# A change to a kernel

A Trainium2 kernel in Tile for eight cores. Each change is traced through the code before it is run; then its result is given, and at the end why.

## The inputs

From the reference program:

~~~python
kernel_name = 'mk_prb_d1_jaxref_r8_1775c2'
~~~

The reference program's inputs, by name, type and shape, before any split over the cores:

~~~text
L0_attn_hidden_states: bfloat16 [8, 256, 128]
L0_attn_Wq: bfloat16 [128, 128]
L0_attn_Wf: bfloat16 [128, 128]
L0_attn_Wi: bfloat16 [128, 128]
L0_attn_g_weight: bfloat16 [128]
L0_attn_Wo: bfloat16 [128, 128]
L0_ffn_centroids: bfloat16 [8, 128]
L0_ffn_Wp: bfloat16 [128, 128]
L0_ffn_bp: bfloat16 [128]
L0_ffn_W1: bfloat16 [8, 128, 512]
L0_ffn_b1: bfloat16 [8, 512]
L0_ffn_W2: bfloat16 [8, 512, 128]
L0_ffn_b2: bfloat16 [8, 128]
~~~

## The kernel

This version passes the check below.

~~~python
import concourse.bass as bass
import concourse.tile as tile
from concourse import mybir
from concourse.libnrt import (
    PhysicalAddress,
    get_dma_mask_from_physical,
    logical_to_physical_core_id,
)
F32 = mybir.dt.float32
F16 = mybir.dt.float16
BF16 = mybir.dt.bfloat16
U32 = mybir.dt.uint32
ALU = mybir.AluOpType
ACT = mybir.ActivationFunctionType
ENG = mybir.EngineType
H = 8
DK = 16
D = 128
T = 256
E = 8
F = 512
PE_BIAS = (0, 1, 2, 3)
def input_shard_spec():
    return {"L0_attn_hidden_states": (("core_a", "core_b", "hbm"), None, None)}
def kernel(tc: tile.TileContext, ins: dict, outs: list) -> None:
    nc = tc.nc
    out = outs[0]
    x_d = ins["L0_attn_hidden_states"]
    V, S, P, PE, SP = nc.vector, nc.scalar, nc.gpsimd, nc.tensor, nc.sync
    with (
        tc.sbuf_pool(name="const", bufs=1) as cp,
        tc.sbuf_pool(name="work", bufs=1) as wp,
        tc.psum_pool(name="ph", bufs=2) as php,
        tc.psum_pool(name="py", bufs=2) as pyp,
        tc.psum_pool(name="pd", bufs=2) as pdp,
        tc.psum_pool(name="po", bufs=1) as pop,
        tc.psum_pool(name="pr", bufs=1) as prp,
        tc.manual_schedule(engines={ENG.PE, ENG.Activation, ENG.DVE, ENG.Pool, ENG.SP}),
    ):
        x = cp.tile([128, 2, D], BF16, name="x")
        wf = cp.tile([D, D], BF16, name="wf")
        wq = cp.tile([D, D], BF16, name="wq")
        wi = cp.tile([D, D], BF16, name="wi")
        wo = cp.tile([D, D], BF16, name="wo")
        wpj = cp.tile([D, D], BF16, name="wpj")
        gw = cp.tile([D, 1], BF16, name="gw")
        bp = cp.tile([D, 1], BF16, name="bp")
        cen = cp.tile([128, D], BF16, name="cen")
        b1r = cp.tile([128, F], BF16, name="b1r")
        b1c = cp.tile([128, E, 4], BF16, name="b1c")
        b2 = cp.tile([128, 2, D], BF16, name="b2")
        w1 = cp.tile([D, E, F], BF16, name="w1")
        w2 = cp.tile([128, E, 4, D], BF16, name="w2")
        land = cp.tile([128, 8, 2 * D], BF16, name="land")
        onesf = cp.tile([128, 128], F32, name="onesf")
        onesb = cp.tile([128, 1], BF16, name="onesb")
        identf = cp.tile([128, 128], F32, name="identf")
        identb = cp.tile([128, 128], BF16, name="identb")
        iden16 = cp.tile([128, 128], F16, name="iden16")
        bo = cp.tile([128, H], BF16, name="bo")
        bow = cp.tile([128, H, DK], BF16, name="bow")
        zb = cp.tile([128, 144], BF16, name="zb")
        pwn = cp.tile([128, 2], F32, name="pwn")
        pwh = cp.tile([128, 4], F32, name="pwh")
        epst = cp.tile([128, 1], F32, name="epst")
        iot = cp.tile([128, E], U32, name="iot")
        xT = cp.tile([D, T + 1], F16, name="xT")
        dx = cp.tile([D, T], F16, name="dx")
        wie = cp.tile([D, DK, H, DK], BF16, name="wie")
        dum = cp.tile([128, 512], BF16, name="dum")
        scr = cp.tile([128, 2], F32, name="scr")
        combp = wp.tile([128, 128], F32, name="combp")
        w1v = ins["L0_ffn_W1"].rearrange("e d f -> d e f")
        w2v = ins["L0_ffn_W2"].rearrange("e (p j) d -> p e j d", j=4)
        SP.dma_start(out=x[:], in_=x_d[0].rearrange("(p i) d -> p i d", i=2))
        S.dma_start(out=wf[:], in_=ins["L0_attn_Wf"][:, :])
        SP.dma_start(out=wi[:], in_=ins["L0_attn_Wi"][:, :])
        S.dma_start(out=wq[:], in_=ins["L0_attn_Wq"][:, :])
        V.memset(dum[:].bitcast(U32), 0)
        V.memset(epst[:], 1e-5)
        V.memset(cen[:].bitcast(U32), 0)
        V.memset(b1r[:].bitcast(U32), 0)
        V.memset(xT[:, 0:1], 0.0)
        V.memset(land[:].bitcast(F32), 0.0)
        V.memset(onesb[:], 1.0)
        SP.dma_start(out=cen[0:E, :], in_=ins["L0_ffn_centroids"][:, :])
        SP.dma_start(out=wpj[:], in_=ins["L0_ffn_Wp"][:, :])
        SP.dma_start(out=bp[:], in_=ins["L0_ffn_bp"][:].rearrange("(p o) -> p o", o=1))
        SP.dma_start(out=w1[:, 0:1], in_=w1v[:, 0:1])
        SP.dma_start(out=b1r[0:E, :], in_=ins["L0_ffn_b1"][:, :])
        SP.dma_start(out=w2[:, 0:1], in_=w2v[:, 0:1])
        SP.dma_start(out=w1[:, 1:3], in_=w1v[:, 1:3])
        SP.dma_start(out=w2[:, 1:3], in_=w2v[:, 1:3])
        SP.dma_start(out=w1[:, 3:5], in_=w1v[:, 3:5])
        SP.dma_start(out=b1c[:], in_=ins["L0_ffn_b1"].rearrange("e (p j) -> p e j", j=4))
        SP.dma_start(out=w2[:, 3:5], in_=w2v[:, 3:5])
        SP.dma_start(out=gw[:], in_=ins["L0_attn_g_weight"][:].rearrange("(p o) -> p o", o=1))
        SP.dma_start(out=w1[:, 5:8], in_=w1v[:, 5:8])
        SP.dma_start(out=wo[:], in_=ins["L0_attn_Wo"][:, :])
        SP.dma_start(out=w2[:, 5:8], in_=w2v[:, 5:8])
        P.memset(onesf[:], 1.0)
        P.affine_select(out=identf[:], in_=onesf[:], pattern=[[-1, 128]], compare_op=ALU.is_equal,
                        fill=0.0, base=0, channel_multiplier=1)
        P.tensor_copy(iden16[:], identf[:])
        P.tensor_copy(identb[:], identf[:])
        P.memset(pwn[:], -0.5)
        P.memset(pwh[:], 0.5)
        P.memset(zb[:], 0.0)
        P.memset(bo[:], 0.125)
        P.affine_select(out=bo[:], in_=bo[:], pattern=[[-DK, H]], compare_op=ALU.is_ge,
                        fill=0.0, base=0, channel_multiplier=1)
        P.affine_select(out=bo[:], in_=bo[:], pattern=[[DK, H]], compare_op=ALU.is_ge,
                        fill=0.0, base=DK - 1, channel_multiplier=-1)
        P.iota(iot[:], pattern=[[1, E]], base=0, channel_multiplier=0)
        P.memset(b2[:].bitcast(U32), 0)
        P.memset(combp[:], 0.0)
        for i in range(2):
            SP.dma_start(out=b2[8 * i : 8 * i + 8, i], in_=ins["L0_ffn_b2"][:, :])
        S.activation(scr[:, 0:1], epst[:], ACT.Sqrt)
        warm = php.tile([128, 512], F32, name="warm", tag="h")
        for _ in range(8):
            PE.matmul(warm[:], lhsT=dum[:, 0:128], rhs=dum[:], start=True, stop=True)
        cj = wp.tile([128, D], F16, name="cj")
        cs = wp.tile([128, 1], F32, name="cs")
        cm_ = wp.tile([128, 1], F32, name="cm_")
        ci = wp.tile([128, 1], F32, name="ci")
        csq = wp.tile([128, D], BF16, name="csq")
        S.activation(csq[:], cen[:], ACT.Square, accum_out=cs[:])
        P.tensor_scalar(cm_[:], cs[:], 1e-14, None, op0=ALU.max)
        P.tensor_tensor(ci[:], cm_[:], pwn[:, 0:1], op=ALU.pow)
        P.tensor_scalar(ci[:], ci[:], 0.95, 1.0, op0=ALU.mult, op1=ALU.min)
        wiv = wi[:].rearrange("d (h j) -> d j h", j=DK)
        def widen(c, eng):
            dst = wie[:, 4 * c : 4 * c + 4]
            src = wiv[:, 4 * c : 4 * c + 4].unsqueeze(3).to_broadcast([D, 4, H, DK])
            if eng is S:
                S.activation(dst, src, ACT.Copy)
            else:
                eng.tensor_copy(dst, src)
        widen(0, P)
        st = wp.tile([128, 2, 6], F32, name="st")
        mv = wp.tile([128, 2, 2], F32, name="mv")
        for i in range(2):
            V.bn_stats(out=st[:, i], in_=x[:, i])
        for i in range(2):
            V.bn_aggr(out=mv[:, i], in_=st[:, i])
        sd = wp.tile([128, 2], F32, name="sd")
        rstd = wp.tile([128, 2], F32, name="rstd")
        S.activation(sd[:], mv[:, :, 1], ACT.Sqrt, bias=epst[:])
        S.activation(scr[:, 1:2], epst[:], ACT.Gelu)
        V.reciprocal(rstd[:], sd[:])
        xn = wp.tile([128, 2, D], F16, name="xn")
        for i in range(2):
            V.tensor_scalar(xn[:, i], x[:, i], mv[:, i, 0:1], rstd[:, i : i + 1],
                            op0=ALU.subtract, op1=ALU.mult)
        xtp = pop.tile([D, 2, 128], F16, name="xtp", tag="o")
        for i in range(2):
            PE.transpose(xtp[:, i], xn[:, i], iden16[:])
        xTt = xT[:, 1 : T + 1]
        V.tensor_copy(xT[:, 1 : T + 1 : 2], xtp[:, 0])
        S.activation(xT[:, 2 : T + 1 : 2], xtp[:, 1], ACT.Copy)
        widen(1, S)
        fps = pdp.tile([128, T], F32, name="fps", tag="d")
        PE.matmul(fps[:], lhsT=wf[:], rhs=xTt, start=True, stop=True)
        V.tensor_tensor(dx[:], xT[:, 0:T], xTt, op=ALU.subtract)
        xp = pyp.tile([D, T], F32, name="xp", tag="y")
        PE.matmul(xp[:], lhsT=wpj[:], rhs=xTt, start=True, stop=True)
        qps = pyp.tile([128, T], F32, name="qps", tag="y")
        PE.matmul(qps[:], lhsT=wq[:], rhs=xTt, start=True, stop=True)
        tf = wp.tile([128, T], F32, name="tf")
        a = wp.tile([128, T], F32, name="a")
        tq = wp.tile([128, T], F32, name="tq")
        q = wp.tile([128, T], BF16, name="q")
        bpf = wp.tile([D, 1], F32, name="bpf")
        xps = wp.tile([D, T], F16, name="xps")
        xpq = wp.tile([D, T], BF16, name="xpq")
        V.tensor_copy(bpf[:], bp[:])
        S.activation(tf[:], fps[:], ACT.Tanh, scale=0.5)
        S.activation(xps[:], xp[:], ACT.Identity, bias=bpf[:])
        S.activation(xpq[:], xp[:], ACT.Square, bias=bpf[:])
        S.activation(tq[:], qps[:], ACT.Tanh, scale=0.5)
        V.tensor_scalar(a[:], tf[:], 0.5, 0.5, op0=ALU.mult, op1=ALU.add)
        P.tensor_scalar(cj[:], cen[:], ci[:], None, op0=ALU.mult)
        P.tensor_copy(zb[:, 15:143:DK], bo[:])
        P.tensor_copy(bow[:], bo[:].unsqueeze(2).to_broadcast([128, H, DK]))
        widen(2, P)
        widen(3, P)
        dtiles = {}
        def dpair(j2):
            dps = pdp.tile([128, 2, T], F32, name="dps", tag="d")
            for jj in range(2):
                PE.matmul(dps[:, jj], lhsT=wie[:, 2 * j2 + jj].rearrange("d h k -> d (h k)"), rhs=dx[:],
                          start=True, stop=True)
            dtiles[j2] = dps
        us = wp.tile([128, DK, T], BF16, name="us")
        qus = wp.tile([128, DK, T], BF16, name="qus")
        def scan(j):
            V.tensor_tensor_scan(us[:, j], dtiles[j // 2][:, j % 2], a[:], 0.0, op0=ALU.add, op1=ALU.mult)
        def qmul(j, eng, n=1):
            if n == 1:
                eng.tensor_tensor(qus[:, j], us[:, j], q[:], op=ALU.mult)
            else:
                eng.tensor_tensor(qus[:, j : j + n], us[:, j : j + n],
                                  q[:].unsqueeze(1).to_broadcast([128, n, T]), op=ALU.mult)
        hps_of = {}
        hs = wp.tile([128, 2 * E, 2, T], BF16, name="hs")
        def mm1(n):
            e, h2 = divmod(n, 2)
            hps = php.tile([128, 2, T], F32, name="hps", tag="h")
            for k in range(2):
                j = 2 * h2 + k
                if e in PE_BIAS:
                    PE.matmul(hps[:, k], lhsT=b1r[:, j::4], rhs=identb[:, e : e + 1].to_broadcast([128, T]),
                              start=True, stop=False)
                PE.matmul(hps[:, k], lhsT=w1[:, e, j::4], rhs=xTt, start=e not in PE_BIAS, stop=True)
            hps_of[n] = hps
        def gelu(n):
            e, h2 = divmod(n, 2)
            if e in PE_BIAS:
                S.activation(hs[:, n], hps_of[n][:], ACT.Gelu)
            else:
                for k in range(2):
                    S.activation(hs[:, n, k], hps_of[n][:, k], ACT.Gelu,
                                 bias=b1f[:, e, 2 * h2 + k : 2 * h2 + k + 1])
        yps = {}
        def mm2(n):
            e, h2 = divmod(n, 2)
            g = e // 2
            if n % 4 == 0:
                yps[g] = pyp.tile([128, 2, 2, D], F32, name="yps", tag="y")
            for i in range(2):
                for k in range(2):
                    PE.matmul(yps[g][:, e % 2, i], lhsT=hs[:, n, k, i::2], rhs=w2[:, e, 2 * h2 + k],
                              start=(n % 4 == 0 and i == 0 and k == 0),
                              stop=(n % 4 == 3 and i == 1 and k == 1), skip_group_check=True)
        def red(j):
            PE.matmul(ops[:], lhsT=zb[:, 15 - j : 143 - j], rhs=qus[:, j], start=False, stop=(j == DK - 1),
                      skip_group_check=True)
        yc = wp.tile([128, E // 2, 2, 2, D], BF16, name="yc")
        def combine(g, eng):
            if eng is S:
                for e2 in range(2):
                    for i in range(2):
                        S.activation(yc[:, g, e2, i], yps[g][:, e2, i], ACT.Copy,
                                     scale=comb[:, i, 2 * g + e2 : 2 * g + e2 + 1])
            else:
                eng.tensor_tensor(yc[:, g], yps[g][:],
                                  comb[:, :, 2 * g : 2 * g + 2].rearrange("p i e -> p e i").unsqueeze(3)
                                  .to_broadcast([128, 2, 2, D]), op=ALU.mult)
        def gather(g):
            for e2 in range(2):
                PE.matmul(rest_ps[:].rearrange("p i d -> p (i d)"), lhsT=identb[:],
                          rhs=yc[:, g, e2].rearrange("p i d -> p (i d)"), start=False,
                          stop=(g == 3 and e2 == 1), skip_group_check=True)
        rt = wp.tile([128, 2, 9], F32, name="rt")
        ss = wp.tile([128, 2], F32, name="ss")
        sm = wp.tile([128, 2], F32, name="sm")
        xn2 = wp.tile([128, 2], F32, name="xn2")
        omx = wp.tile([128, 2], F32, name="omx")
        cn2 = wp.tile([128, E], F32, name="cn2")
        omc = wp.tile([128, E], F32, name="omc")
        base = wp.tile([128, 2, E], F32, name="base")
        df = wp.tile([128, 2, E], F32, name="df")
        dn = wp.tile([128, 2, E], F32, name="dn")
        na = wp.tile([128, 2, E], F32, name="na")
        mx = wp.tile([128, 2, 8], F32, name="mx")
        mi = wp.tile([128, 2, 8], U32, name="mi")
        ar = wp.tile([128, 2, 2], F32, name="ar")
        zm = wp.tile([128, 2, 2], F32, name="zm")
        z = wp.tile([128, 2, 2], F32, name="z")
        rc = wp.tile([128, 2], F32, name="rc")
        tw = wp.tile([128, 2, 2], F32, name="tw")
        cm = wp.tile([128, 2, 2, E], F32, name="cm")
        comb = combp[:, 0:16].rearrange("p (i e) -> p i e", i=2)
        cT = wp.tile([D, E], F16, name="cT")
        b1f = wp.tile([128, E, 4], F32, name="b1f")
        gwf = wp.tile([D, 1], F32, name="gwf")
        wog = wp.tile([D, D], BF16, name="wog")
        qv = wp.tile([128, T], BF16, name="qv")
        dpair(0)
        mm1(0)
        ctp = prp.tile([D, 128], F16, name="ctp", tag="r")
        PE.transpose(ctp[:], cj[:], iden16[:])
        S.activation(cT[:], ctp[:, 0:E], ACT.Copy)
        rps = prp.tile([128, 3, 16], F32, name="rps", tag="r")
        PE.matmul(rps[:, 2, 0:8], lhsT=cs[:].to_broadcast([128, 128]), rhs=identf[:, 0:8], start=True, stop=True)
        for i in range(2):
            PE.matmul(rps[:, i, 0:1], lhsT=xpq[:, i::2], rhs=onesb[:], start=True, stop=True)
        for i in range(2):
            PE.matmul(rps[:, i, 1:9], lhsT=xps[:, i::2], rhs=cT[:], start=True, stop=True)
        scan(0)
        gelu(0)
        mm1(1)
        V.tensor_copy(rt[:], rps[:, 0:2, 0:9])
        V.tensor_scalar(cn2[:], rps[:, 2, 0:8], 0.9025, None, op0=ALU.min)
        P.tensor_scalar(ss[:], rt[:, :, 0], 1e-14, None, op0=ALU.max)
        P.tensor_tensor(sm[:], ss[:], pwn[:], op=ALU.pow)
        dpair(1)
        scan(1)
        gelu(1)
        V.scalar_tensor_tensor(q[:], in0=tq[:], scalar=1.0, in1=qps[:], op0=ALU.add, op1=ALU.mult)
        V.tensor_scalar(omc[:], cn2[:], -1.0, 1.0, op0=ALU.mult, op1=ALU.add)
        P.tensor_scalar(xn2[:], ss[:], 0.9025, None, op0=ALU.min)
        P.tensor_scalar(omx[:], xn2[:], -1.0, 1.0, op0=ALU.mult, op1=ALU.add)
        P.tensor_scalar(sm[:], sm[:], -1.9, -2.0, op0=ALU.mult, op1=ALU.max)
        for i in range(2):
            P.tensor_scalar(base[:, i], cn2[:], xn2[:, i : i + 1], None, op0=ALU.add)
        for i in range(2):
            P.tensor_scalar(dn[:, i], omc[:], omx[:, i : i + 1], 1e-7, op0=ALU.mult, op1=ALU.add)
        P.tensor_tensor(df[:], rt[:, :, 1:9], sm[:].unsqueeze(2).to_broadcast([128, 2, E]), op=ALU.mult)
        P.tensor_tensor(df[:], df[:], base[:], op=ALU.add)
        V.reciprocal(dn[:], dn[:])
        P.tensor_tensor(df[:], df[:], dn[:], op=ALU.mult)
        P.tensor_scalar(na[:], df[:], 5e-8, -2.0, op0=ALU.max, op1=ALU.mult)
        mm1(2)
        mm2(0)
        scan(2)
        gelu(2)
        vq = pop.tile([128, 2, T], F32, name="vq", tag="o")
        PE.matmul(vq[:, 0], lhsT=wi[:], rhs=xTt, start=True, stop=True)
        PE.matmul(vq[:, 1], lhsT=bow[:].rearrange("p h k -> p (h k)"), rhs=q[:], start=True, stop=True)
        vsb = wp.tile([128, T], F32, name="vsb")
        dpair(2)
        mm1(3)
        mm2(1)
        S.activation(vsb[:], vq[:, 0], ACT.Copy)
        scan(3)
        gelu(3)
        V.tensor_tensor(qv[:], vq[:, 1], vsb[:], op=ALU.mult)
        mm1(4)
        mm2(2)
        ops = pop.tile([128, T], F32, name="ops", tag="o")
        scan(4)
        gelu(4)
        rest_ps = prp.tile([128, 2, D], F32, name="rest_ps", tag="r")
        PE.matmul(rest_ps[:].rearrange("p i d -> p (i d)"), lhsT=identb[:], rhs=x[:].rearrange("p i d -> p (i d)"),
                  start=True, stop=False, skip_group_check=True)
        dpair(3)
        mm1(5)
        mm2(3)
        PE.matmul(ops[:], lhsT=identb[:], rhs=qv[:], start=True, stop=False, skip_group_check=True)
        scan(5)
        gelu(5)
        V.tensor_copy(b1f[:], b1c[:])
        mm1(6)
        mm2(4)
        scan(6)
        gelu(6)
        for i in range(2):
            V.max(out=mx[:, i], in_=na[:, i])
        mm1(7)
        dpair(4)
        mm2(5)
        scan(7)
        V.tensor_scalar(ar[:], mx[:, :, 0:2], -1.0, 1.0, op0=ALU.mult, op1=ALU.add)
        V.scalar_tensor_tensor(zm[:], in0=mx[:, :, 0:2], scalar=-2.0, in1=mx[:, :, 0:2], op0=ALU.add, op1=ALU.mult)
        for i in range(2):
            V.max_index(out=mi[:, i], in_max=mx[:, i], in_values=na[:, i])
        gelu(7)
        qmul(0, P)
        P.tensor_tensor(z[:], zm[:], pwh[:].rearrange("p (a b) -> p a b", a=2), op=ALU.pow)
        P.tensor_tensor(z[:], z[:], ar[:], op=ALU.add)
        scan(8)
        V.tensor_tensor(cm[:], iot[:].unsqueeze(1).unsqueeze(1).to_broadcast([128, 2, 2, E]),
                        mi[:, :, 0:2].unsqueeze(3).to_broadcast([128, 2, 2, E]), op=ALU.is_equal)
        V.reciprocal(rc[:], z[:, :, 1])
        V.tensor_tensor(rc[:], rc[:], z[:, :, 0], op=ALU.mult)
        V.tensor_scalar(tw[:, :, 0], rc[:], 1.0, None, op0=ALU.add)
        V.reciprocal(tw[:, :, 0], tw[:, :, 0])
        V.tensor_tensor(tw[:, :, 1], rc[:], tw[:, :, 0], op=ALU.mult)
        P.tensor_tensor(cm[:], cm[:], tw[:].unsqueeze(3).to_broadcast([128, 2, 2, E]), op=ALU.mult)
        P.tensor_tensor(comb, cm[:, :, 0], cm[:, :, 1], op=ALU.add)
        mm1(8)
        mm2(6)
        red(0)
        gelu(8)
        V.tensor_copy(gwf[:], gw[:])
        qmul(1, P)
        mm1(9)
        dpair(5)
        mm2(7)
        red(1)
        scan(9)
        gelu(9)
        qmul(2, P)
        S.activation(wog[:], wo[:], ACT.Copy, scale=gwf[:])
        mm1(10)
        scan(10)
        gelu(10)
        qmul(3, P)
        mm1(11)
        dpair(6)
        scan(11)
        gelu(11)
        qmul(4, P)
        mm1(12)
        red(2)
        scan(12)
        gelu(12)
        qmul(5, P)
        cbp = php.tile([128, 128], F32, name="cbp", tag="h")
        PE.transpose(cbp[:], combp[:], identf[:])
        cbT = wp.tile([128, 128], BF16, name="cbT")
        S.activation(cbT[:], cbp[:], ACT.Copy)
        combine(0, V)
        mm1(13)
        dpair(7)
        red(3)
        mm2(8)
        scan(13)
        gelu(13)
        qmul(6, P)
        for i in range(2):
            PE.matmul(rest_ps[:, i], lhsT=cbT[:], rhs=b2[:, i], start=False, stop=False, skip_group_check=True)
        combine(1, V)
        mm1(14)
        mm2(9)
        red(4)
        gather(0)
        scan(14)
        gelu(14)
        qmul(7, P)
        mm1(15)
        mm2(10)
        mm2(11)
        red(5)
        gather(1)
        scan(15)
        gelu(15)
        S.activation(scr[:, 0:1], epst[:], ACT.Sqrt)
        qmul(8, P)
        mm2(12)
        mm2(13)
        red(6)
        qmul(14, V, 2)
        qmul(9, P)
        combine(2, V)
        qmul(12, V, 2)
        mm2(14)
        mm2(15)
        red(7)
        red(8)
        qmul(10, V, 2)
        red(14)
        red(12)
        red(13)
        red(9)
        red(10)
        red(11)
        red(15)
        gather(2)
        osb = wp.tile([128, T], BF16, name="osb")
        osq = wp.tile([128, T], BF16, name="osq")
        V.tensor_copy(osb[:], ops[:])
        S.activation(osq[:], ops[:], ACT.Square)
        combine(3, V)
        gather(3)
        os2 = php.tile([128, 2], F32, name="os2", tag="h")
        for i in range(2):
            PE.matmul(os2[:, i : i + 1], lhsT=osq[:, i::2], rhs=onesb[:], start=True, stop=True)
        rs = wp.tile([128, 2], F32, name="rs")
        S.activation(rs[:], os2[:], ACT.Sqrt, scale=1.0 / D, bias=epst[:])
        aps = pdp.tile([128, 2, D], F32, name="aps", tag="d")
        for i in range(2):
            PE.matmul(aps[:, i], lhsT=osb[:, i::2], rhs=wog[:], start=True, stop=True)
        rest = wp.tile([128, 2, D], F32, name="rest")
        S.activation(rest[:], rest_ps[:], ACT.Copy)
        V.reciprocal(rs[:], rs[:])
        mine = wp.tile([128, 2, D], BF16, name="mine")
        for i in range(2):
            V.scalar_tensor_tensor(mine[:, i], in0=aps[:, i], scalar=rs[:, i : i + 1], in1=rest[:, i],
                                   op0=ALU.mult, op1=ALU.add)
        outv = out.rearrange("r (p i) d -> p r (i d)", i=2)
        mine_f = mine[:].rearrange("p i d -> p (i d)")
        SP.dma_start(out=outv[:, 0], in_=mine_f)
        with tc.collective(replica_groups=[list(range(8))], shared_outs=[land[:]], sems=1) as cc:
            for arm in tc.SwitchCoreId([mybir.EngineType.Pool]):
                rank = arm.logical % 8
                base = arm.logical - rank
                root = logical_to_physical_core_id(base, arm.node_id_4, trn_type="TRN2")
                phys = int(arm) % 128
                if rank == 0:
                    total = 0
                    for r in range(1, 8):
                        src = logical_to_physical_core_id(base + r, arm.node_id_4, trn_type="TRN2")
                        total += bin(get_dma_mask_from_physical(src, root)).count("1")
                    cc.wait_entry_barrier(synchronizes=[land[:]])
                    cc.wait_inc(cc.sems[0], total, acquire=[land[:]])
                else:
                    pa = PhysicalAddress.from_phys(root, node_id=arm.node_id_4)
                    cc.remote_dma(land[:, rank, :], mine_f, remote_sem=cc.sems[0], pid=pa.pnc,
                                  routing_id=pa.rid, dma_engine_mask=get_dma_mask_from_physical(phys, root))
        SP.dma_start(out=outv[:, 1:8], in_=land[:, 1:8])
~~~

## The check

Each version is built for the chip and then run in the instruction-level simulator with its race detector on. The run must end, and the outputs must be finite and agree with the reference within bounds. A version can fail by a data race, a semaphore race, a deadlock, NaN or inf, wrong values, a read of memory that it has not written, or a refusal by the build. The simulator fills memory that was never written with NaN and refuses most reads of bytes that still belong to an earlier tile. Tile gives a tile its slot at its first write; tiles of one tag take their slots in the order in which the code first writes them, while other ready work may be reordered; a deadlock over slots is found when the kernel is built.

## Change 1, to the kernel above

~~~diff
--- before.py
+++ after.py
@@ -32,9 +32,8 @@
         tc.sbuf_pool(name="work", bufs=1) as wp,
         tc.psum_pool(name="ph", bufs=2) as php,
         tc.psum_pool(name="py", bufs=2) as pyp,
-        tc.psum_pool(name="pd", bufs=2) as pdp,
+        tc.psum_pool(name="pd", bufs=3) as pdp,
         tc.psum_pool(name="po", bufs=1) as pop,
-        tc.psum_pool(name="pr", bufs=1) as prp,
         tc.manual_schedule(engines={ENG.PE, ENG.Activation, ENG.DVE, ENG.Pool, ENG.SP}),
     ):
         x = cp.tile([128, 2, D], BF16, name="x")
@@ -73,18 +72,18 @@
         w1v = ins["L0_ffn_W1"].rearrange("e d f -> d e f")
         w2v = ins["L0_ffn_W2"].rearrange("e (p j) d -> p e j d", j=4)
         SP.dma_start(out=x[:], in_=x_d[0].rearrange("(p i) d -> p i d", i=2))
+        S.dma_start(out=cen[0:E, :], in_=ins["L0_ffn_centroids"][:, :])
+        SP.dma_start(out=wi[:], in_=ins["L0_attn_Wi"][:, :])
         S.dma_start(out=wf[:], in_=ins["L0_attn_Wf"][:, :])
-        SP.dma_start(out=wi[:], in_=ins["L0_attn_Wi"][:, :])
-        S.dma_start(out=wq[:], in_=ins["L0_attn_Wq"][:, :])
+        V.memset(cen[:].bitcast(U32), 0)
         V.memset(dum[:].bitcast(U32), 0)
         V.memset(epst[:], 1e-5)
-        V.memset(cen[:].bitcast(U32), 0)
         V.memset(b1r[:].bitcast(U32), 0)
         V.memset(xT[:, 0:1], 0.0)
         V.memset(land[:].bitcast(F32), 0.0)
         V.memset(onesb[:], 1.0)
-        SP.dma_start(out=cen[0:E, :], in_=ins["L0_ffn_centroids"][:, :])
         SP.dma_start(out=wpj[:], in_=ins["L0_ffn_Wp"][:, :])
+        SP.dma_start(out=wq[:], in_=ins["L0_attn_Wq"][:, :])
         SP.dma_start(out=bp[:], in_=ins["L0_ffn_bp"][:].rearrange("(p o) -> p o", o=1))
         SP.dma_start(out=w1[:, 0:1], in_=w1v[:, 0:1])
         SP.dma_start(out=b1r[0:E, :], in_=ins["L0_ffn_b1"][:, :])
@@ -125,25 +124,29 @@
         cm_ = wp.tile([128, 1], F32, name="cm_")
         ci = wp.tile([128, 1], F32, name="ci")
         csq = wp.tile([128, D], BF16, name="csq")
-        S.activation(csq[:], cen[:], ACT.Square, accum_out=cs[:])
-        P.tensor_scalar(cm_[:], cs[:], 1e-14, None, op0=ALU.max)
-        P.tensor_tensor(ci[:], cm_[:], pwn[:, 0:1], op=ALU.pow)
-        P.tensor_scalar(ci[:], ci[:], 0.95, 1.0, op0=ALU.mult, op1=ALU.min)
         wiv = wi[:].rearrange("d (h j) -> d j h", j=DK)
         def widen(c, eng):
             dst = wie[:, 4 * c : 4 * c + 4]
             src = wiv[:, 4 * c : 4 * c + 4].unsqueeze(3).to_broadcast([D, 4, H, DK])
-            if eng is S:
-                S.activation(dst, src, ACT.Copy)
-            else:
-                eng.tensor_copy(dst, src)
-        widen(0, P)
+            eng.tensor_copy(dst, src)
         st = wp.tile([128, 2, 6], F32, name="st")
         mv = wp.tile([128, 2, 2], F32, name="mv")
         for i in range(2):
             V.bn_stats(out=st[:, i], in_=x[:, i])
         for i in range(2):
             V.bn_aggr(out=mv[:, i], in_=st[:, i])
+        V.scalar_tensor_tensor(csq[:], in0=cen[:], scalar=1.0, in1=cen[:], op0=ALU.mult, op1=ALU.mult,
+                               accum_out=cs[:])
+        P.tensor_scalar(cm_[:], cs[:], 1e-14, None, op0=ALU.max)
+        P.tensor_tensor(ci[:], cm_[:], pwn[:, 0:1], op=ALU.pow)
+        P.tensor_scalar(ci[:], ci[:], 0.95, 1.0, op0=ALU.mult, op1=ALU.min)
+        widen(0, P)
+        P.tensor_scalar(cj[:], cen[:], ci[:], None, op0=ALU.mult)
+        widen(1, P)
+        P.tensor_copy(zb[:, 15:143:DK], bo[:])
+        P.tensor_copy(bow[:], bo[:].unsqueeze(2).to_broadcast([128, H, DK]))
+        widen(2, P)
+        widen(3, P)
         sd = wp.tile([128, 2], F32, name="sd")
         rstd = wp.tile([128, 2], F32, name="rstd")
         S.activation(sd[:], mv[:, :, 1], ACT.Sqrt, bias=epst[:])
@@ -153,13 +156,12 @@
         for i in range(2):
             V.tensor_scalar(xn[:, i], x[:, i], mv[:, i, 0:1], rstd[:, i : i + 1],
                             op0=ALU.subtract, op1=ALU.mult)
-        xtp = pop.tile([D, 2, 128], F16, name="xtp", tag="o")
-        for i in range(2):
-            PE.transpose(xtp[:, i], xn[:, i], iden16[:])
+        xtp = [pop.tile([D, 128], F16, name="xtp0", tag="o"), pyp.tile([D, 128], F16, name="xtp1", tag="y")]
+        for i in range(2):
+            PE.transpose(xtp[i][:], xn[:, i], iden16[:])
         xTt = xT[:, 1 : T + 1]
-        V.tensor_copy(xT[:, 1 : T + 1 : 2], xtp[:, 0])
-        S.activation(xT[:, 2 : T + 1 : 2], xtp[:, 1], ACT.Copy)
-        widen(1, S)
+        V.tensor_copy(xT[:, 1 : T + 1 : 2], xtp[0][:])
+        S.activation(xT[:, 2 : T + 1 : 2], xtp[1][:], ACT.Copy)
         fps = pdp.tile([128, T], F32, name="fps", tag="d")
         PE.matmul(fps[:], lhsT=wf[:], rhs=xTt, start=True, stop=True)
         V.tensor_tensor(dx[:], xT[:, 0:T], xTt, op=ALU.subtract)
@@ -180,11 +182,6 @@
         S.activation(xpq[:], xp[:], ACT.Square, bias=bpf[:])
         S.activation(tq[:], qps[:], ACT.Tanh, scale=0.5)
         V.tensor_scalar(a[:], tf[:], 0.5, 0.5, op0=ALU.mult, op1=ALU.add)
-        P.tensor_scalar(cj[:], cen[:], ci[:], None, op0=ALU.mult)
-        P.tensor_copy(zb[:, 15:143:DK], bo[:])
-        P.tensor_copy(bow[:], bo[:].unsqueeze(2).to_broadcast([128, H, DK]))
-        widen(2, P)
-        widen(3, P)
         dtiles = {}
         def dpair(j2):
             dps = pdp.tile([128, 2, T], F32, name="dps", tag="d")
@@ -234,7 +231,7 @@
                               start=(n % 4 == 0 and i == 0 and k == 0),
                               stop=(n % 4 == 3 and i == 1 and k == 1), skip_group_check=True)
         def red(j):
-            PE.matmul(ops[:], lhsT=zb[:, 15 - j : 143 - j], rhs=qus[:, j], start=False, stop=(j == DK - 1),
+            PE.matmul(ops, lhsT=zb[:, 15 - j : 143 - j], rhs=qus[:, j], start=False, stop=(j == DK - 1),
                       skip_group_check=True)
         yc = wp.tile([128, E // 2, 2, 2, D], BF16, name="yc")
         def combine(g, eng):
@@ -249,7 +246,7 @@
                                   .to_broadcast([128, 2, 2, D]), op=ALU.mult)
         def gather(g):
             for e2 in range(2):
-                PE.matmul(rest_ps[:].rearrange("p i d -> p (i d)"), lhsT=identb[:],
+                PE.matmul(rest_ps, lhsT=identb[:],
                           rhs=yc[:, g, e2].rearrange("p i d -> p (i d)"), start=False,
                           stop=(g == 3 and e2 == 1), skip_group_check=True)
         rt = wp.tile([128, 2, 9], F32, name="rt")
@@ -279,43 +276,44 @@
         qv = wp.tile([128, T], BF16, name="qv")
         dpair(0)
         mm1(0)
-        ctp = prp.tile([D, 128], F16, name="ctp", tag="r")
+        ctp = pdp.tile([D, 128], F16, name="ctp", tag="d")
         PE.transpose(ctp[:], cj[:], iden16[:])
         S.activation(cT[:], ctp[:, 0:E], ACT.Copy)
-        rps = prp.tile([128, 3, 16], F32, name="rps", tag="r")
+        rps = pop.tile([128, 3, 16], F32, name="rps", tag="o")
         PE.matmul(rps[:, 2, 0:8], lhsT=cs[:].to_broadcast([128, 128]), rhs=identf[:, 0:8], start=True, stop=True)
+        mm1(1)
         for i in range(2):
             PE.matmul(rps[:, i, 0:1], lhsT=xpq[:, i::2], rhs=onesb[:], start=True, stop=True)
         for i in range(2):
             PE.matmul(rps[:, i, 1:9], lhsT=xps[:, i::2], rhs=cT[:], start=True, stop=True)
         scan(0)
         gelu(0)
-        mm1(1)
+        dpair(1)
         V.tensor_copy(rt[:], rps[:, 0:2, 0:9])
         V.tensor_scalar(cn2[:], rps[:, 2, 0:8], 0.9025, None, op0=ALU.min)
-        P.tensor_scalar(ss[:], rt[:, :, 0], 1e-14, None, op0=ALU.max)
+        V.tensor_scalar(ss[:], rt[:, :, 0], 1e-14, None, op0=ALU.max)
         P.tensor_tensor(sm[:], ss[:], pwn[:], op=ALU.pow)
-        dpair(1)
+        P.tensor_scalar(sm[:], sm[:], -1.9, -2.0, op0=ALU.mult, op1=ALU.max)
+        P.tensor_tensor(df[:], rt[:, :, 1:9], sm[:].unsqueeze(2).to_broadcast([128, 2, E]), op=ALU.mult)
         scan(1)
         gelu(1)
+        V.tensor_scalar(xn2[:], ss[:], 0.9025, None, op0=ALU.min)
+        V.tensor_scalar(omc[:], cn2[:], -1.0, 1.0, op0=ALU.mult, op1=ALU.add)
         V.scalar_tensor_tensor(q[:], in0=tq[:], scalar=1.0, in1=qps[:], op0=ALU.add, op1=ALU.mult)
-        V.tensor_scalar(omc[:], cn2[:], -1.0, 1.0, op0=ALU.mult, op1=ALU.add)
-        P.tensor_scalar(xn2[:], ss[:], 0.9025, None, op0=ALU.min)
-        P.tensor_scalar(omx[:], xn2[:], -1.0, 1.0, op0=ALU.mult, op1=ALU.add)
-        P.tensor_scalar(sm[:], sm[:], -1.9, -2.0, op0=ALU.mult, op1=ALU.max)
-        for i in range(2):
-            P.tensor_scalar(base[:, i], cn2[:], xn2[:, i : i + 1], None, op0=ALU.add)
-        for i in range(2):
-            P.tensor_scalar(dn[:, i], omc[:], omx[:, i : i + 1], 1e-7, op0=ALU.mult, op1=ALU.add)
-        P.tensor_tensor(df[:], rt[:, :, 1:9], sm[:].unsqueeze(2).to_broadcast([128, 2, E]), op=ALU.mult)
-        P.tensor_tensor(df[:], df[:], base[:], op=ALU.add)
-        V.reciprocal(dn[:], dn[:])
-        P.tensor_tensor(df[:], df[:], dn[:], op=ALU.mult)
-        P.tensor_scalar(na[:], df[:], 5e-8, -2.0, op0=ALU.max, op1=ALU.mult)
+        V.tensor_scalar(omx[:], xn2[:], -1.0, 1.0, op0=ALU.mult, op1=ALU.add)
+        V.tensor_tensor(base[:], xn2[:].unsqueeze(2).to_broadcast([128, 2, E]),
+                        cn2[:].unsqueeze(1).to_broadcast([128, 2, E]), op=ALU.add)
+        for i in range(2):
+            V.tensor_scalar(dn[:, i], omc[:], omx[:, i : i + 1], 1e-7, op0=ALU.mult, op1=ALU.add)
         mm1(2)
         mm2(0)
         scan(2)
         gelu(2)
+        V.reciprocal(dn[:], dn[:])
+        P.tensor_tensor(df[:], df[:], base[:], op=ALU.add)
+        P.tensor_tensor(df[:], df[:], dn[:], op=ALU.mult)
+        P.tensor_scalar(na[:], df[:], 5e-8, -2.0, op0=ALU.max, op1=ALU.mult)
+        qmul(0, P)
         vq = pop.tile([128, 2, T], F32, name="vq", tag="o")
         PE.matmul(vq[:, 0], lhsT=wi[:], rhs=xTt, start=True, stop=True)
         PE.matmul(vq[:, 1], lhsT=bow[:].rearrange("p h k -> p (h k)"), rhs=q[:], start=True, stop=True)
@@ -327,133 +325,126 @@
         scan(3)
         gelu(3)
         V.tensor_tensor(qv[:], vq[:, 1], vsb[:], op=ALU.mult)
+        for i in range(2):
+            V.max(out=mx[:, i], in_=na[:, i])
         mm1(4)
         mm2(2)
-        ops = pop.tile([128, T], F32, name="ops", tag="o")
+        acc = pop.tile([128, 2, T], F32, name="acc", tag="o")
+        ops = acc[:, 0]
+        rest_ps = acc[:, 1]
         scan(4)
+        V.tensor_scalar(ar[:], mx[:, :, 0:2], -1.0, 1.0, op0=ALU.mult, op1=ALU.add)
+        V.scalar_tensor_tensor(zm[:], in0=mx[:, :, 0:2], scalar=-2.0, in1=mx[:, :, 0:2], op0=ALU.add, op1=ALU.mult)
+        for i in range(2):
+            V.max_index(out=mi[:, i], in_max=mx[:, i], in_values=na[:, i])
+        P.tensor_tensor(z[:], zm[:], pwh[:].rearrange("p (a b) -> p a b", a=2), op=ALU.pow)
+        P.tensor_tensor(z[:], z[:], ar[:], op=ALU.add)
         gelu(4)
-        rest_ps = prp.tile([128, 2, D], F32, name="rest_ps", tag="r")
-        PE.matmul(rest_ps[:].rearrange("p i d -> p (i d)"), lhsT=identb[:], rhs=x[:].rearrange("p i d -> p (i d)"),
-                  start=True, stop=False, skip_group_check=True)
         dpair(3)
         mm1(5)
         mm2(3)
-        PE.matmul(ops[:], lhsT=identb[:], rhs=qv[:], start=True, stop=False, skip_group_check=True)
+        PE.matmul(ops, lhsT=identb[:], rhs=qv[:], start=True, stop=False, skip_group_check=True)
+        PE.matmul(rest_ps, lhsT=identb[:], rhs=x[:].rearrange("p i d -> p (i d)"),
+                  start=False, stop=False, skip_group_check=True)
         scan(5)
         gelu(5)
         V.tensor_copy(b1f[:], b1c[:])
+        V.tensor_tensor(cm[:], iot[:].unsqueeze(1).unsqueeze(1).to_broadcast([128, 2, 2, E]),
+                        mi[:, :, 0:2].unsqueeze(3).to_broadcast([128, 2, 2, E]), op=ALU.is_equal)
         mm1(6)
         mm2(4)
+        dpair(4)
         scan(6)
         gelu(6)
-        for i in range(2):
-            V.max(out=mx[:, i], in_=na[:, i])
+        V.tensor_copy(gwf[:], gw[:])
+        V.reciprocal(rc[:], z[:, :, 1])
+        V.tensor_tensor(rc[:], rc[:], z[:, :, 0], op=ALU.mult)
         mm1(7)
-        dpair(4)
         mm2(5)
         scan(7)
-        V.tensor_scalar(ar[:], mx[:, :, 0:2], -1.0, 1.0, op0=ALU.mult, op1=ALU.add)
-        V.scalar_tensor_tensor(zm[:], in0=mx[:, :, 0:2], scalar=-2.0, in1=mx[:, :, 0:2], op0=ALU.add, op1=ALU.mult)
-        for i in range(2):
-            V.max_index(out=mi[:, i], in_max=mx[:, i], in_values=na[:, i])
-        gelu(7)
-        qmul(0, P)
-        P.tensor_tensor(z[:], zm[:], pwh[:].rearrange("p (a b) -> p a b", a=2), op=ALU.pow)
-        P.tensor_tensor(z[:], z[:], ar[:], op=ALU.add)
-        scan(8)
-        V.tensor_tensor(cm[:], iot[:].unsqueeze(1).unsqueeze(1).to_broadcast([128, 2, 2, E]),
-                        mi[:, :, 0:2].unsqueeze(3).to_broadcast([128, 2, 2, E]), op=ALU.is_equal)
-        V.reciprocal(rc[:], z[:, :, 1])
-        V.tensor_tensor(rc[:], rc[:], z[:, :, 0], op=ALU.mult)
         V.tensor_scalar(tw[:, :, 0], rc[:], 1.0, None, op0=ALU.add)
         V.reciprocal(tw[:, :, 0], tw[:, :, 0])
-        V.tensor_tensor(tw[:, :, 1], rc[:], tw[:, :, 0], op=ALU.mult)
-        P.tensor_tensor(cm[:], cm[:], tw[:].unsqueeze(3).to_broadcast([128, 2, 2, E]), op=ALU.mult)
-        P.tensor_tensor(comb, cm[:, :, 0], cm[:, :, 1], op=ALU.add)
+        gelu(7)
+        dpair(5)
         mm1(8)
         mm2(6)
+        scan(8)
+        V.tensor_tensor(tw[:, :, 1], rc[:], tw[:, :, 0], op=ALU.mult)
+        V.tensor_tensor(cm[:], cm[:], tw[:].unsqueeze(3).to_broadcast([128, 2, 2, E]), op=ALU.mult)
+        V.tensor_tensor(comb, cm[:, :, 0], cm[:, :, 1], op=ALU.add)
+        gelu(8)
+        for j in range(1, 12):
+            qmul(j, P)
+        mm1(9)
+        mm2(7)
         red(0)
-        gelu(8)
-        V.tensor_copy(gwf[:], gw[:])
-        qmul(1, P)
-        mm1(9)
-        dpair(5)
-        mm2(7)
+        scan(9)
+        combine(0, V)
+        gelu(9)
+        S.activation(wog[:], wo[:], ACT.Copy, scale=gwf[:])
+        dpair(6)
+        mm1(10)
         red(1)
-        scan(9)
-        gelu(9)
-        qmul(2, P)
-        S.activation(wog[:], wo[:], ACT.Copy, scale=gwf[:])
-        mm1(10)
         scan(10)
         gelu(10)
-        qmul(3, P)
         mm1(11)
-        dpair(6)
-        scan(11)
-        gelu(11)
-        qmul(4, P)
-        mm1(12)
-        red(2)
-        scan(12)
-        gelu(12)
-        qmul(5, P)
         cbp = php.tile([128, 128], F32, name="cbp", tag="h")
         PE.transpose(cbp[:], combp[:], identf[:])
         cbT = wp.tile([128, 128], BF16, name="cbT")
+        mm2(8)
+        gather(0)
+        combine(1, V)
+        scan(11)
+        gelu(11)
         S.activation(cbT[:], cbp[:], ACT.Copy)
-        combine(0, V)
+        dpair(7)
+        mm1(12)
+        mm2(9)
+        red(2)
+        red(3)
+        scan(12)
+        gelu(12)
+        for i in range(2):
+            PE.matmul(rest_ps[:, 128 * i : 128 * i + 128], lhsT=cbT[:], rhs=b2[:, i], start=False, stop=False,
+                      skip_group_check=True)
+        gather(1)
         mm1(13)
-        dpair(7)
-        red(3)
-        mm2(8)
+        mm2(10)
+        red(4)
+        red(5)
         scan(13)
         gelu(13)
-        qmul(6, P)
-        for i in range(2):
-            PE.matmul(rest_ps[:, i], lhsT=cbT[:], rhs=b2[:, i], start=False, stop=False, skip_group_check=True)
-        combine(1, V)
         mm1(14)
-        mm2(9)
-        red(4)
-        gather(0)
+        mm2(11)
+        red(6)
         scan(14)
+        qmul(12, V, 2)
         gelu(14)
-        qmul(7, P)
         mm1(15)
-        mm2(10)
-        mm2(11)
-        red(5)
-        gather(1)
+        mm2(12)
+        red(7)
+        red(8)
+        combine(2, V)
         scan(15)
         gelu(15)
         S.activation(scr[:, 0:1], epst[:], ACT.Sqrt)
-        qmul(8, P)
-        mm2(12)
         mm2(13)
-        red(6)
+        red(9)
+        mm2(14)
+        gather(2)
         qmul(14, V, 2)
-        qmul(9, P)
-        combine(2, V)
-        qmul(12, V, 2)
-        mm2(14)
-        mm2(15)
-        red(7)
-        red(8)
-        qmul(10, V, 2)
-        red(14)
+        red(10)
         red(12)
         red(13)
-        red(9)
-        red(10)
+        mm2(15)
+        combine(3, V)
         red(11)
+        red(14)
         red(15)
-        gather(2)
         osb = wp.tile([128, T], BF16, name="osb")
         osq = wp.tile([128, T], BF16, name="osq")
-        V.tensor_copy(osb[:], ops[:])
-        S.activation(osq[:], ops[:], ACT.Square)
-        combine(3, V)
+        V.tensor_copy(osb[:], ops)
+        S.activation(osq[:], ops, ACT.Square)
         gather(3)
         os2 = php.tile([128, 2], F32, name="os2", tag="h")
         for i in range(2):
@@ -464,7 +455,7 @@
         for i in range(2):
             PE.matmul(aps[:, i], lhsT=osb[:, i::2], rhs=wog[:], start=True, stop=True)
         rest = wp.tile([128, 2, D], F32, name="rest")
-        S.activation(rest[:], rest_ps[:], ACT.Copy)
+        S.activation(rest[:].rearrange("p i d -> p (i d)"), rest_ps, ACT.Copy)
         V.reciprocal(rs[:], rs[:])
         mine = wp.tile([128, 2, D], BF16, name="mine")
         for i in range(2):
~~~

### Trace

1. The diff, hunk by hunk.
- Pools: `pdp` goes from 2 to 3 bufs; `prp` is gone.
- Loads: the `cen[0:E]` DMA moves to S, ahead of `V.memset(cen[:].bitcast(U32), 0)`; the `wq` DMA moves to SP.
- Centroid norm: `csq`/`cs` move from S to `V.scalar_tensor_tensor` with `accum_out`. The P work (`ci`, `cj`, `zb`, `bow`, `widen`) moves earlier.
- Transposes: `xtp` becomes two tiles, tags "o" and "y".
- `red` and `gather` use the access patterns `ops` and `rest_ps` directly.
- `ctp` goes to tag "d", `rps` to "o". The routing arithmetic is spread over V and P.
- `ops` and `rest_ps` become halves of `acc`, tag "o"; the first `rest_ps` matmul takes `start=False`.
- The schedule is reordered: routing earlier, `combine`/`gather` earlier, and P's products become `for j in range(1, 12): qmul(j, P)` after `gelu(8)`.
- The tail reads `ops` and `rest_ps` as patterns.

2. PSUM space. ph 2 + py 2 + pd 3 + po 1 = 8 banks. `acc` is 2 x 256 x 4 = 2048 bytes, exactly one bank. The 8 banks per partition suffice.

3. Tag "o", one slot. First writes in order: `xtp0`, `rps`, `vq`, `acc`. `xtp0` is freed by the V copy into `xT`. `rps` is freed by V's `rt` and `cn2` copies, which wait for nothing later on PE. `vq` is freed by `vsb` on S and `qv` on V, and the first `acc` matmul itself needs `qv`. No cycle.

4. Tag "y", two slots: `xtp1`, `xp`, `qps`, then `yps` 0 to 3. `qps` takes the slot of `xtp1` after S copies it. `yps[0]` waits for `xps` and `xpq`; `yps[1]`, at `mm2(4)`, waits for `tq` and `q`. `yps[2]`, at `mm2(8)`, waits for `combine(0, V)`, whose sums end at `mm2(3)`. `yps[3]`, at `mm2(12)`, waits for `combine(1, V)`, which needs `mm2(7)`. All lie earlier on PE.

5. Tag "d", three slots: `fps`, `dps0`, `ctp`, `dps1`, `dps2` and on. `dps1` waits for `tf`, `dps2` for the `cT` copy, `dps3` for scans 0 and 1, `dps4` for scans 2 and 3, `dps7` for scans 8 and 9. Those scans need only earlier `dpair` calls. Tag "h": `cbp` follows `hps11` and waits for `gelu(10)`; `hps12` waits for `gelu(11)`; `hps13` waits for the `cbT` copy, which S issues before `gelu(12)`. The slots close.

6. The shared bank `acc`. Does `rest_ps` with `start=False` lose its first value? `PE.matmul(ops, ... start=True` precedes it on PE, and the Trainium skill's PSUM page states that `first_mm` clears bits over the whole bank in the written quadrants, and that a matmul without it overwrites where the bit is clear. Both write 128 partitions, so `rest_ps` columns 256 to 511 are overwritten first and accumulated afterwards. No later matmul into `acc` sets `start=True`. At the tail V and S read `ops` while `gather(3)` writes the other half; the accesses belong to one tile, so the bank tracker orders them.

7. Operands. The new routing steps on V take SBUF inputs; `q` takes one PSUM tensor, `qps`. P's operands are all SBUF. `combp` is zeroed by P before V writes `comb`. `ss` is written by V before P reads it for `sm`. These close.

8. `cen`. Which write is last?
`S.dma_start(out=cen[0:E, :], ...)`
`V.memset(cen[:].bitcast(U32), 0)`
The DMA writes partitions 0 to 7; the memset covers all 128. The dependency follows the traced order, so the memset waits for the DMA and then zeroes those rows. No later line loads `cen`. Then `cs` = 0, `cm_` = 1e-14, `ci` = min(0.95e7, 1) = 1, and `cj` = 0; `cT` is zero and `cn2` is zero. Every expert gets the same distance, so routing ignores the centroids. The numbers stay finite: `dn` includes 1e-7, and `na` is at most -1e-7. By itself this gives finite wrong values on every schedule.

9. P's products. Where do their inputs come from? The lines are
`scan(8)` ... `gelu(8)`
`for j in range(1, 12):` / `qmul(j, P)`
`mm1(9)` ... `scan(9)`.
`qmul(j, P)` reads `us[:, j]`, written only by `scan(j)`. First trip, j = 1: `scan(1)` is already traced. Middle trip, j = 8: `scan(8)` stands just above. j = 9: `scan(9)` is traced later, after `red(0)`. Last trip, j = 11: `scan(11)` follows `combine(1, V)`, further still.

10. Could the tile dependencies make the products wait for scans 9 to 11? A read gets its wait from writes already traced. For `us[:, 9]`, `us[:, 10]` and `us[:, 11]` there are none at that point; `scan(9)` instead becomes a later write that must follow the read. So P reads the bytes before they exist. `us` is a bufs=1 work tile with no memset, and scans 0 to 8 fill only 9 of its 16 rows of T.

11. The remaining products. `qmul(12, V, 2)` follows `scan(13)` and `scan(14)`; `qmul(14, V, 2)` follows `scan(15)`. `qmul(0, P)` follows `scan(0)` and `q`. Each `red(j)` comes after its `qmul`. Only j = 9, 10 and 11 are unfilled; their NaN would go through `red(9)` to `red(11)` into `ops`, and so to the output.

12. Weighing. Two faults are certain on every schedule: the zeroed centroids (finite, seen only by comparing the output) and P's read of `us[:, 9:12]` before any write. The second is met during the run, before any output exists. The forecast is a failure at the read of unwritten `us`; NaN as the reported symptom is the nearest alternative, with wrong values behind it.

Verdict before the run: it reads memory that it has not written, or goes out of bounds (chance of passing: 2 in 100).

### Result

The version read memory that it had not written, or went out of bounds.

~~~text
concourse.bass_interp.WorkerFailure: Worker process crashed during simulation: 1 (exit code 1), 2 (exit code 1), 3 (exit code 1), 4 (exit code 1), 5 (exit code 1), 6 (exit code 1), 7 (exit code 1), 8 (exit code 1)
Worker 1 raised RuntimeError: Attempt to read data for sbuf tensor us_254 (id: 56) accessed memory that's uninitialized
(The other workers' errors are in this exception's `raised`, and on stderr.)
~~~

## Trying a fix

Steps 9 and 10 found this: `us_254` (id: 56) is tile `us`, read by `qmul(j, P)` for j = 9, 10, 11 ahead of its scans. Those three products must follow their own scans. Step 8's slip is mended too: the memset of `cen` goes before its load.

~~~diff
--- before.py
+++ after.py
@@ -73,8 +73,8 @@
         w2v = ins["L0_ffn_W2"].rearrange("e (p j) d -> p e j d", j=4)
         SP.dma_start(out=x[:], in_=x_d[0].rearrange("(p i) d -> p i d", i=2))
+        V.memset(cen[:].bitcast(U32), 0)
         S.dma_start(out=cen[0:E, :], in_=ins["L0_ffn_centroids"][:, :])
         SP.dma_start(out=wi[:], in_=ins["L0_attn_Wi"][:, :])
         S.dma_start(out=wf[:], in_=ins["L0_attn_Wf"][:, :])
-        V.memset(cen[:].bitcast(U32), 0)
         V.memset(dum[:].bitcast(U32), 0)
         V.memset(epst[:], 1e-5)
@@ -374,5 +374,5 @@
         V.tensor_tensor(comb, cm[:, :, 0], cm[:, :, 1], op=ALU.add)
         gelu(8)
-        for j in range(1, 12):
+        for j in range(1, 9):
             qmul(j, P)
         mm1(9)
@@ -380,4 +380,5 @@
         red(0)
         scan(9)
+        qmul(9, P)
         combine(0, V)
         gelu(9)
@@ -387,4 +388,5 @@
         red(1)
         scan(10)
+        qmul(10, P)
         gelu(10)
         mm1(11)
@@ -396,4 +398,5 @@
         combine(1, V)
         scan(11)
+        qmul(11, P)
         gelu(11)
         S.activation(cbT[:], cbp[:], ACT.Copy)
~~~

Every product now reads a row of `us` whose scan is traced above it, and `red(9)` to `red(11)` still come later. The centroid rows survive the memset. No tile or slot is added, and no V instruction waits on the moved products before the tail, so no cycle appears. The remaining risk is a value fault hidden so far, in the `accum_out` of the V square or in the shared bank `acc`; both look sound, so a pass is likely. Chance of passing: 87 in 100.

The patched version passed the check.

The run confirms that the version passes with both mends in, that of the products and that of `cen`; neither was tried alone, nor was the patched version run on a chip. The patch cures the fault and gives up only the single loop and the place of the `cen` load ahead of its memset. The forecast's "no V instruction waits on the moved products before the tail" is false: `combine(3, V)` needs `mm2(15)`, behind `red(9)` and `red(10)` on PE; no cycle follows. All three products could also stand after `scan(11)`.

## Why change 1 failed

The rule, from the dependency tracking the code relies on, is that a read waits for writes already traced and not for a write traced later. Before the change each product stood below the scan of its row, those of rows 10 and 11 in `qmul(10, V, 2)`, and the memset of `cen` stood above its load.

By the code, a chip would be harmed too: P would multiply whatever bytes lay in `us`, and `red(9)` to `red(11)` would add them to `ops` (not run).

The trace in hindsight. Step 9 decided it, by setting the loop's trips against the position of each scan; step 10 closed the way out through dependencies. Step 1 is false where it says that all the P work it lists moves earlier: the `ci` lines and `widen(0, P)` move later, below the `bn_aggr` calls, and `widen(1, S)` becomes P's. Neither fault turns on this. Step 8's fault was mended in the same try; its finite wrong values were never seen, as the simulation of the failing version stopped first. The error settles step 12's choice between a refused read and NaN at the output. The build went through, which agrees with steps 2 to 5 on space and slots. The failure left step 6 on the shared bank of `acc` untested; the patched version keeps that layout and passed, which agrees with it.

To carry over. When a change gathers per-index work into one loop at an earlier place, check for every index that its producer is already traced above the loop; when a load moves, check which side of the buffer's clearing memset it lands on.
